# A change to a kernel

A Trainium2 kernel in raw Bass. Each change is traced through the code before it is run; then its result is given, and at the end why.

## The inputs

From the reference program:

~~~python
kernel_name = 'mk_xattn_seq_d4_seqx_r4_6b6b76'
~~~

The reference program's inputs, by name, type and shape:

~~~text
x: float32 [32, 128, 512]
ctx_2048: float32 [32, 128, 512]
mask_Bx1xSxS2_ff0: float32 [32, 1, 128, 128]
mask_BxS2_bf1: bool [32, 128]
L0_xattn_Wq: float32 [512, 512]
L0_xattn_bq: float32 [512]
L0_xattn_Wk: float32 [512, 128]
L0_xattn_bk: float32 [128]
L0_xattn_Wv: float32 [512, 128]
L0_xattn_bv: float32 [128]
L0_xattn_Wo: float32 [512, 512]
L0_xattn_bo: float32 [512]
L0_xattn_gamma: float32 [512]
L0_xattn_beta: float32 [512]
L1_xattn_Wg: float32 [64, 128]
L1_xattn_bg: float32 [64]
L1_xattn_Wtheta: float32 [64, 128]
L1_xattn_btheta: float32 [64]
L1_xattn_Wphi: float32 [64, 128]
L1_xattn_bphi: float32 [64]
L1_xattn_Wz: float32 [128, 64]
L1_xattn_bz: float32 [128]
L1_xattn_gamma: float32 [128]
L1_xattn_beta: float32 [128]
L2_xattn_ln1_w: float32 [512]
L2_xattn_ln1_b: float32 [512]
L2_xattn_ln2_w: float32 [512]
L2_xattn_ln2_b: float32 [512]
L2_xattn_maa_x: float32 [512]
L2_xattn_maa_w1: float32 [512, 160]
L2_xattn_maa_w2: float32 [5, 32, 512]
L2_xattn_maa_stack: float32 [1, 5, 512]
L2_xattn_time_decay: float32 [512]
L2_xattn_td_w1: float32 [512, 64]
L2_xattn_td_w2: float32 [64, 512]
L2_xattn_u: float32 [32, 16, 1]
L2_xattn_Wr: float32 [512, 512]
L2_xattn_Wk: float32 [512, 512]
L2_xattn_Wv: float32 [512, 512]
L2_xattn_Wg: float32 [512, 512]
L2_xattn_Wo: float32 [512, 512]
L2_xattn_gn_w: float32 [512]
L2_xattn_gn_b: float32 [512]
L2_xattn_ffn_maa_k: float32 [512]
L2_xattn_ffn_maa_r: float32 [512]
L2_xattn_Wfk: float32 [512, 512]
L2_xattn_Wfr: float32 [512, 512]
L2_xattn_Wfv: float32 [512, 512]
L3_xattn_ln1_w: float32 [512]
L3_xattn_ln1_b: float32 [512]
L3_xattn_q_w: float32 [512, 512]
L3_xattn_q_b: float32 [512]
L3_xattn_k_w: float32 [512, 512]
L3_xattn_k_b: float32 [512]
L3_xattn_v_w: float32 [512, 512]
L3_xattn_v_b: float32 [512]
L3_xattn_cproj_w: float32 [512, 512]
L3_xattn_cproj_b: float32 [512]
L3_xattn_ln2_w: float32 [512]
L3_xattn_ln2_b: float32 [512]
L3_xattn_fc_w: float32 [512, 2048]
L3_xattn_fc_b: float32 [2048]
L3_xattn_proj_w: float32 [2048, 512]
L3_xattn_proj_b: float32 [512]
~~~

## The kernel

This version passes the check below. Parts that the changes do not touch are left out, as marked.

~~~python
from contextlib import ExitStack
import numpy as np
import concourse.bass as bass
from concourse import mybir
F32 = mybir.dt.float32
U32 = mybir.dt.uint32
U8 = mybir.dt.uint8
ALU = mybir.AluOpType
ACT = mybir.ActivationFunctionType
AX = mybir.AxisListType
B, T, D = 32, 128, 512
P = 128
KC = D // P
G = 4
NG = B // G
TOK = G * T
# ... lines 17 to 25 left out
    def __init__(self, reg, mult=1, add=0):
        self.reg, self.mult, self.add = reg, mult, add
# ... lines 28 to 31 left out
    def exists(self):
        return self.reg is not None or self.add >= 0
class Signal:
    def __init__(self, sem, per):
        self.sem, self.per, self.seen = sem, per, 0
    def up(self, n=1):
        self.seen += n
        return self.sem, n
    def __call__(self, turn, k):
        turn = turn if isinstance(turn, Turn) else Turn(turn)
# ... lines 42 to 46 left out
    def before(self, turn, k=None):
        turn = turn if isinstance(turn, Turn) else Turn(turn)
        return self(turn + -1, self.per if k is None else k)
class Ring:
    def __init__(self, items, filled, emptied, banks=RING):
        assert len(items) % banks == 0, len(items)
        self.at = {name: n for n, (name, _) in enumerate(items)}
        self.who = [who for _, who in items]
        self.filled, self.emptied, self.banks = filled, emptied, banks
        self.nth = [self.who[:n + 1].count(w) for n, w in enumerate(self.who)]
    def bank(self, *name):
        return self.at[name] % self.banks
    def ready(self, turn, name, moved=()):
# ... lines 60 to 65 left out
    def full(self, turn, *name):
        return self.filled(turn, self.at[name] + 1)
    def full_before(self, turn, *name):
        return self.filled.before(turn, self.at[name] + 1)
    def out(self, turn, *name):
        n = self.at[name]
        return self.emptied[self.who[n]](turn, self.nth[n])
# ... lines 73 to 76 left out
    def ready(self, turn, name, moved=()):
        return super().ready(turn + self.lag[name[0]], name, moved)
    def full(self, turn, *name):
        return super().full(turn + self.lag[name[0]], *name)
    def out(self, turn, *name):
        return super().out(turn + self.lag[name[0]], *name)
def vec_column(name):
    at = VECS.index(name)
    wide = VECS.index("L3_xattn_fc_b")
    return KC * at if at <= wide else KC * wide + 4 * D // P
def phase_a(nc, dram, stats, kept):
    G = 2
    N = B // G
    TOK = G * T
    NH, KVH, HD = 32, 8, 16
    RH = NH // 2
    WIDE = 2 * HD
    NR = 2 * G
    CI = 64
    SLOTS = [
# ... lines 97 to 103 left out
    ITEMS = {}
    for s in OFF:
# ... lines 106 to 111 left out
        elif s[0] in "qky" or s[:2] == "wy":
            ITEMS[s] = [((s,), "act")]
        elif s[:2] == "pv" or s[0] in "ov":
            ITEMS[s] = [((s,), "dve")]
        else:
            ITEMS[s] = []
    with ExitStack() as ctx:
# ... lines 119 to 125 stand in the diff
        wk, wv = sb("wk", [P, KC, P]), sb("wv", [P, KC, P])
        wgT, wthT, wphT, wzT = sb("wgT", [P, CI]), sb("wthT", [P, 2 * CI]), sb("wphT", [P, 2 * CI]), sb("wzT", [2 * CI, P])
        vec, bk, ci, bz = sb("vec", [P, KC]), sb("bk", [P, 1]), sb("ci", [2 * CI, 2]), sb("bz", [P, 1])
        rows, ident = sb("rows", [P, 3 * D + P + CI]), sb("ident", [P, P])
        bo, gamma, beta = rows[:, 0:D], rows[:, D:2 * D], rows[:, 2 * D:3 * D]
        bv, bg = rows[:, 3 * D:3 * D + P], rows[:, 3 * D + P:]
        half, ones = sb("half", [P, 1]), sb("ones", [P, 3 * HD])
# ... lines 133 to 137 left out
        S, probsT = pair("S", [P, RH, T]), pair("probsT", [P, RH, T])
        negmax = pair("negmax", [P, RH])
        rec, attT = sb("rec", [P, 2 * T]), pair("attT", [P, KC, T])
        bn, mv = pair("bn", [P, 6]), pair("mv", [P, 2])
        veps, rstd = pair("veps", [P, 1]), pair("rstd", [P, 1])
# ... lines 143 to 148 left out
        pR = ctx.enter_context(nc.psum_tensor("a_pR", [P, RING, 512], F32))
        items = [item for slot in SLOTS for s, _ in slot for item in ITEMS[s]]
        OFF.update({name + g: OFF["th" + g] for name in ("gx", "ph") for g in "01"})
        emptied = {w: sig("emptied_" + w, [i[1] for i in items].count(w)) for w in ("act", "dve")}
        ring = Ring(items, sig("filled", len(items)), emptied)
        loaded_w, loaded_rest, held = sig("loaded_w", 0), sig("loaded_rest", 0), sig("held", 0)
        x_loaded, c_loaded, mask_loaded, k_loaded = sig("x_loaded", 16), sig("c_loaded", 16), sig("mask_loaded", 16), sig("k_loaded", 16 * 32)
# ... lines 156 to 159 left out
        scored, masked, max_found, shifted = (sig(n, NR) for n in ("scored", "masked", "max_found", "shifted"))
        den_inverted = sig("den_inverted", NR)
        xb_ready, var_ready, rstd_ready, whitened, scaled, x1_ready = ([sig(n + str(g), 1) for g in range(G)] for n in
# ... lines 163 to 166 left out
        signals = [ring.filled, emptied["act"], emptied["dve"], x_loaded, c_loaded, mask_loaded, k_loaded, scored, masked, max_found, shifted,
# ... lines 168 to 176 left out
        def full(j, *name):
            return ring.full(when(j, name), *name)
        def out(j, *name):
            return ring.out(when(j, name), *name)
        def take(eng, j, *name):
            eng.wait_ge(*full(j, *name))
            return pR[:, ring.bank(*name), :]
        def run(eng, step, skip):
# ... lines 185 to 198 left out
        def skipped(eng, who):
            def skip(at, s):
                mine = [name for name, w in ITEMS[s] if who in (None, w)]
                if mine:
                    n = ring.at[mine[0]]
                    for name in mine if who is None else ():
                        for free in ring.ready(at, name):
                            eng.wait_ge(*free)
                    eng.wait_ge(*(ring.filled(at, n) if who is None else emptied[who](at, ring.nth[n] - 1)))
                    eng.sem_inc(*(ring.filled if who is None else emptied[who]).up(len(mine)))
            return skip
# ... lines 210 to 213 left out
            def wait(value):
                sp.wait_ge(*value)
                sp.sem_inc(held.sem, 1)
# ... lines 217 to 318 left out
            def fill(j, *name, moved=()):
                for wait in ring.ready(when(j, name), name, moved):
                    pe.wait_ge(*wait)
                return pR[:, ring.bank(*name), :]
# ... lines 323 to 341 left out
            def turned(j, s, n):
                pe.wait_ge(*shifted(j, n + 1))
                for b in range(2):
                    bank = fill(j, s, b)
                    for i in range(4):
                        mm = nc.tensor.transpose(bank[:, i * T:i * T + T], S[n % 2][:, 8 * (s[1] == "b") + 4 * b + i, :], ident[:, :])
                    mm.then_inc(*ring.filled.up())
# ... lines 349 to 625 left out
def phase_b(nc, dram, norm, kept):
    G = 2
    N = B // G
    TOK = G * T
    NH, HD = 32, 16
# ... lines 631 to 633 left out
    SLOTS = len(LEVELS) + 2
    STEPS = G * SLOTS
    DM, DD = 32, 64
    LORA = ["k", "w", "v", "r", "g"]
    PAIRS = {"a": ("m0", "m1"), "b": ("m2", "m3")}
    LAG = {"p": 1, "l": 0, "f": -1, "e": -2}
# ... lines 640 to 666 left out
        who = "dve" if name[0] in "mgo" and name != "gn" or name[:2] == "fv" else "act"
# ... lines 668 to 673 left out
    items = [item for kind, step in table for item in fills(kind, step)]
# ... lines 675 to 677 left out
    OUT_SLOTS = 6
# ... lines 679 to 681 left out
        left = {g: {"K": list(range(KC)), "V": list(range(GC))} for g in range(first, first + groups)}
        order = []
        for turn in turns:
# ... lines 685 to 696 left out
    GC, NEARLY = 4, 3
# ... lines 698 to 700 left out
    with ExitStack() as ctx:
        def sb(name, shape, dt=F32):
            return ctx.enter_context(nc.sbuf_tensor("b_" + name, shape, dt))
        def sig(name, per):
            return Signal(ctx.enter_context(nc.semaphore("b_" + name)), per)
        def pair(name, shape, dt=F32):
            return [sb(name + str(i), shape, dt) for i in range(2)]
        W = {n: kept[n] if n in kept else sb("w" + n, [P, KC, D]) for n in ("Wk", "Wv", "Wr", "Wg", "Wo", "Wfk", "Wfr", "Wfv")}
        w1, w2a, w2b = sb("w1", [P, KC, 5 * DM]), sb("w2a", [P, D]), sb("w2b", [G * DM, D])
# ... lines 710 to 712 left out
        half = sb("half", [P, 1])
        state = sb("state", [P, B, 2, KC])
        def col(name, c, j=0):
            at = vec_column(name) + KC * j + c
            return vec[:, at:at + 1]
# ... lines 718 to 727 left out
        usum, s0 = pair("usum", [P, G, NH]), pair("s0", [P, KC, G, HD])
        R, A = sb("R", [P, 2, KC, T]), sb("A", [P, NH, T])
# ... lines 730 to 734 left out
        bn, mv = [sb("bn0", [P, G, 6]), sb("bn1", [P, G, 6])], [sb("mv0", [P, G, 2]), sb("mv1", [P, G, 2])]
        veps, rstd = [sb("veps0", [P, G]), sb("veps1", [P, G])], [sb("rstd0", [P, G]), sb("rstd1", [P, G])]
# ... lines 737 to 747 left out
        pR = ctx.enter_context(nc.psum_tensor("b_pR", [P, RING, 512], F32))
        def ring_of(name, items, banks=2):
# ... lines 750 to 753 left out
        y_loaded, s0_loaded, stored = sig("y_loaded", 32), sig("s0_loaded", 16), sig("stored", 16 * G)
        R_, S_ = ring_of("r", items, banks=RING), ring_of("s", s_items, banks=1)
        wy_normed, x2_ready, x2_saved, x2_back = sig("wy_normed", G), sig("x2_ready", G), sig("x2_saved", 16), sig("x2_back", 16)
        var_ready, rstd_ready, xn_ready, first_set, shifted = ([sig(n + str(i), k) for i in range(2)] for n, k in
                                                               (("var", 1), ("rstd", 1), ("xn", G), ("first", 1), ("shifted", 1)))
# ... lines 759 to 769 left out
        signals = [loaded_w, loaded_k, loaded_v, loaded_f, consts, held, y_loaded, s0_loaded, stored, wy_normed, x2_ready, x2_saved, x2_back, u0_ready, xm_ready, m4_half, decay_ready, tanh_g,
                   ruk_ready, masks_set, r_split, r_moved, k_moved, w_paired, r_joined, s0_spread, own_ready, gn_centred, gn_squared, gn_var, gn_root, gn_ready,
                   z_ready, xk_ready, xr_ready, squared, x4_ready, gn_step] + ln_step + var_ready + rstd_ready + xn_ready + first_set + shifted
        for ring in (R_, S_):
# ... lines 774 to 799 left out
        def fill(pe, ring, psum, turn, *name, moved=()):
            for wait in ring.ready(turn, name, moved):
                pe.wait_ge(*wait)
            return psum[:, ring.bank(*name), :]
        def take(eng, ring, psum, turn, *name):
            eng.wait_ge(*ring.full(turn, *name))
            return psum[:, ring.bank(*name), :]
# ... lines 807 to 818 left out
        def run(eng, scan, project, finish, who="", unit=None):
# ... lines 820 to 867 left out
            def wait(value):
                sp.wait_ge(*value)
                sp.sem_inc(held.sem, 1)
# ... lines 871 to 889 left out
            def store(i):
                for g in range(G):
                    wait(x4_ready(i, g + 1))
                    sp.dma_start(dram["x4"][bass.ds(i.times(G, g), 1), :, :].rearrange("b t d -> t (b d)"), x2[:, g, :])\
                        .then_inc(*stored.up(16))
# ... lines 895 to 908 left out
                for tile, src in ((W["Wv"], dram["x4"][0:GC, :, :].rearrange("b t d -> t b d")), (W["Wg"], dram["L3_xattn_q_w"].rearrange("(k p) n -> p k n", p=P)),
                                  (W["Wk"], dram["k"][0, :, :, :]), (W["Wr"], dram["v"][0:GC, :, :].rearrange("b t d -> t b d")),
                                  (wyg, dram["rows_c"][:, D:].rearrange("p (g d) -> p g d", g=2))):
# ... lines 912 to 1027 left out
            def turned(ring, psum, i, name, src):
                for h in range(2):
                    bank = fill(pe, ring, psum, i, name, h)
                    for m in range(2):
                        for g in range(G):
                            mm = nc.tensor.transpose(bank[:, (m * G + g) * T:(m * G + g + 1) * T],
                                                     src[:, g, (2 * h + m) * P:(2 * h + m + 1) * P], ident[:, :])
                    mm.then_inc(*ring.filled.up())
# ... lines 1036 to 1503 left out
        def _(pool):
# ... lines 1505 to 1515 left out
            def project(i, par, s):
# ... lines 1517 to 1522 left out
                elif s[0] in PAIRS and s != "b0" or s == "m4":
                    for name, h in [("m4", 0), ("m4", 1)] if s == "m4" else [(m, int(s[1])) for m in PAIRS[s[0]]]:
                        j = int(name[1])
                        pool.wait_ge(*(m4_half(i, 1) if (name, h) == ("m4", 0) else R_.out(i, name, h)))
                        part = xm[j][:, 2 * h:2 * h + 2, :].rearrange("p k (g t) -> p (k g) t", g=G)
# ... lines 1528 to 1534 left out
            def pair_totals(i, par):
                for h in LEVELS[:-1]:
                    if h == 1:
                        pairs = wT[par][:, :, :].rearrange("p c (g n two) -> p c g n two", g=G, two=2)
                        dst = Wh[:, 0:W_at[4]].rearrange("p (g c n) -> p c g n", g=G, c=KC)
# ... lines 1540 to 1584 left out
            run(pool, scan, project, finish)
        wrong = {s.sem.name: (s.per, s.seen) for s in signals if s.per and s.seen % s.per}
        assert not wrong, wrong
def phase_c(nc, dram, kept):
# ... lines 1589 to 1610 stand in the diff
        def sb(name, shape, dt=F32):
            return ctx.enter_context(nc.sbuf_tensor("c_" + name, shape, dt))
        def sig(name, per):
            return Signal(ctx.enter_context(nc.semaphore("c_" + name)), per)
        def pair(name, shape):
            return [sb(name + str(i), shape) for i in range(2)]
        W = {"q_w": kept["Wg"], "cproj_w": sb("cproj_w", [P, KC, D])}
        fc_w, proj_w = sb("fc_w", [P, KC, 4 * D]), sb("proj_w", [P, FC, D])
# ... lines 1619 to 1636 stand in the diff
        k_loaded, v_loaded, mask_loaded = sig("k_loaded", 16), sig("v_loaded", 16), sig("mask_loaded", 16)
# ... lines 1638 to 1646 stand in the diff
        def col(name, c):
            at = vec_column(name) + c
            return vec[:, at:at + 1]
        def when(j, name):
            return j + (1 - LAG[name[0]])
        def full(j, *name):
            return ring.full(when(j, name), *name)
        def out(j, *name):
            return ring.out(when(j, name), *name)
        def take(eng, j, *name):
            eng.wait_ge(*full(j, *name))
            return pR[:, ring.bank(*name), :]
        def run(eng, step, skip):
            def turn(i, static):
                for s in TABLE:
                    if not static or 0 <= i.add + LAG[s] < NG:
                        step(i + LAG[s], s, int(s[1:]) if s[1:].isdigit() else 0)
                    else:
                        skip(i + 1, s)
            turn(Turn(None, add=-1), True)
# ... lines 1667 to 1683 stand in the diff
                sp.sem_inc(s.sem, s.per)
            def wait(value):
                sp.wait_ge(*value)
                sp.sem_inc(held.sem, 1)
# ... lines 1688 to 1691 left out
            def load_v(j):
                if (j + -1).exists():
                    wait(full(j + -1, "p%d" % (NU - 1)))
                sp.dma_start(v_tm[:, :, :], v_v[:, bass.ds(j.times(G), G), :]).then_inc(*v_loaded.up(16))
            def load_mask(j):
                sp.dma_start(mask_u8[:, :], m_v[:, bass.ds(j.times(TOK), TOK)]).then_inc(*mask_loaded.up(16))
# ... lines 1698 to 1704 stand in the diff
            def turn(i, static):
                def has(j):
# ... lines 1707 to 1720 stand in the diff
                        wait(res_ready(i + 1, g + 1))
                        load_rows(i + 2, g)
            for ready in x_loaded + [k_loaded, v_loaded]:
                sp.sem_inc(*ready.up(16))
# ... lines 1725 to 1736 left out
        def _(pe):
            def fill(j, *name, needs=()):
                at, n = when(j, name), ring.at[name] - RING
                last = {ring.who[n]: (at if n >= 0 else at + -1, ring.nth[n])}
                for other in needs:
                    turn, n = when(j, other), ring.at[other]
                    who, per = ring.who[n], emptied[ring.who[n]].per
                    if who not in last or turn.add * per + ring.nth[n] > last[who][0].add * per + last[who][1]:
                        last[who] = (turn, ring.nth[n])
                for who, (turn, nth) in last.items():
                    pe.wait_ge(*emptied[who](turn, nth))
                return pR[:, ring.bank(*name), :]
            def turned(j, s, src):
                for c in range(KC):
                    bank = fill(j, s, c)
                    for g in range(G):
                        mm = nc.tensor.transpose(bank[:, g * T:g * T + T], src[:, g, c * P:c * P + P], ident[:, :])
                    mm.then_inc(*ring.filled.up())
            def linear(j, s, w, at, src, moved):
                bank = fill(j, s, needs=[(moved, KC - 1)])
                for c in range(KC):
                    mm = nc.tensor.matmul(bank, w[:, c, at * P:at * P + P], src[:, c, :], start=(c == 0), stop=(c == KC - 1))
                mm.then_inc(*ring.filled.up())
# ... lines 1760 to 1769 stand in the diff
                    c, pair_ = divmod(n, 2)
                    if n == 0:
                        pe.wait_ge(*k_loaded(j, 16))
                    pe.wait_ge(*(masked(j, n) if n else masked.before(j)))
# ... lines 1774 to 1788 left out
                elif s[0] == "p":
                    c, pair_ = divmod(n, 2)
# ... lines 1791 to 1802 left out
                elif s[0] == "o":
                    pe.wait_ge(loaded_att.sem, loaded_att.seen)
                    bank = fill(j, s, needs=[("p%d" % (NU - 2 + n // 2),)])
                    for c in range(KC):
                        mm = nc.tensor.matmul(bank, attT[:, c, n * T:n * T + T], W["cproj_w"][:, c, :], start=(c == 0), stop=(c == KC - 1))
# ... lines 1808 to 1821 stand in the diff
                bank = take(act, j, *name)
                nc.scalar.activation(dst, bank, func, **kw).then_inc(*emptied["act"].up())
            def step(j, s, n):
                if s[0] == "q":
                    act.wait_ge(*(scored(j, 2 * n - 2) if n >= 2 else scored.before(j)))
# ... lines 1827 to 1833 stand in the diff
                elif s[0] == "t":
                    if n >= 2:
                        act.wait_ge(*full(j, "p%d" % (n - 2)))
                    elif (j + -1).exists():
# ... lines 1838 to 1851 stand in the diff
            def statistics(j, which, g):
                k = 2 * (which * G + g)
                nc.vector.bn_stats(bn[:, g, :], x[:, g, :]).then_inc(*stats_step.up())
                dve.wait_ge(*stats_step(j, k + 1))
                dve.sem_inc(held.sem, 1)
                nc.vector.bn_aggr(mv[:, g, :], bn[:, g, :]).then_inc(*stats_step.up())
                dve.wait_ge(*stats_step(j, k + 2))
# ... lines 1859 to 1872 stand in the diff
                    nc.vector.tensor_scalar(limit[:, :], mask_u8[:, :], 2.0, -1.0, ALU.mult, ALU.add).then_inc(*limit_sign.up())
                    dve.wait_ge(*limit_sign(j, 1))
                    nc.vector.tensor_scalar(limit[:, :], limit[:, :], FMAX, None, ALU.mult).then_inc(*limit_ready.up())
                elif s[0] == "s":
                    pair_ = n % 2
# ... lines 1878 to 1884 left out
                    nc.vector.scalar_tensor_tensor(out=S[n % 2][:, :, :].rearrange("p (r b) t -> p r (b t)", b=2), in0=pS[:, :, at],
                                                   scalar=float(np.float32(1) / np.sqrt(HD).astype(np.float32)),
                                                   in1=limit[:, at].unsqueeze(1).to_broadcast([P, P // HD, 2 * T]), op0=ALU.mult, op1=ALU.min)\
                        .then_inc(*masked.up())
                    dve.wait_ge(*masked(j, n + 1))
# ... lines 1890 to 1904 stand in the diff
                    nc.vector.tensor_tensor(x[:, n, :], x[:, n, :], bank, ALU.add).then_inc(*emptied["dve"].up())
# ... lines 1906 to 1922 stand in the diff
            pool.wait_ge(consts.sem, 1)
            def deviation(j, which, g):
                pool.wait_ge(*var_ready(j, which * G + g + 1))
                nc.gpsimd.tensor_tensor(rstd[:, g:g + 1], veps[:, g:g + 1], half[:, 0:1], ALU.pow).then_inc(*rstd_ready.up())
            def step(j, s, n):
# ... lines 1928 to 1932 left out
                elif s == "w1":
                    for g in range(G):
                        deviation(j, 0, g)
                    pool.wait_ge(*whitened(j, G))
                    nc.gpsimd.tensor_tensor(x[:, :, :], x[:, :, :], cproj_b.unsqueeze(1).to_broadcast([P, G, D]), ALU.add).then_inc(*xb_ready.up())
                elif s[0] == "s":
                    pool.wait_ge(*max_found(j, n + 1))
                    nc.gpsimd.tensor_tensor(S[n % 2][:, :, :], S[n % 2][:, :, :], negmax[n % 2][:, :].unsqueeze(2).to_broadcast([P, UH, T]), ALU.add)\
# ... lines 1941 to 1954 stand in the diff
            sp.dma_start(par[:, :], dram["L1_affine"]).then_inc(loaded, 16)
        @block.gpsimd
        def _(pool):
            pool.wait_ge(var_ready, 2)
            nc.gpsimd.tensor_tensor(rstd[:, :], mv[:, 1:2], half[:, :], ALU.pow).then_inc(rstd_ready, 1)
        @block.vector
        def _(dve):
# ... lines 1962 to 1967 left out
            nc.vector.tensor_tensor(norm[:, 0:1], rstd[:, :], par[:, 0:1], ALU.mult).then_inc(step, 1)
            dve.wait_ge(step, 2)
            nc.vector.tensor_tensor(mv[:, 0:1], mv[:, 0:1], norm[:, 0:1], ALU.mult).then_inc(step, 1)
            dve.wait_ge(step, 3)
            nc.vector.tensor_tensor(norm[:, 1:2], par[:, 1:2], mv[:, 0:1], ALU.subtract).then_inc(step, 1)
# ... lines 1973 to 1988 stand in the diff
    a = {n: np.asarray(v) for n, v in inputs.items()}
    out = {n: a[n] for n in ("x", "ctx_2048", "mask_Bx1xSxS2_ff0", "L0_xattn_Wq", "L0_xattn_Wk", "L0_xattn_Wv", "L0_xattn_Wo",
# ... lines 1991 to 2014 left out
def kernel(**inputs):
# ... lines 2016 to 2019 left out
    dram = {n: nc.dram_tensor(n, v.shape, mybir.dt.from_np(v.dtype), kind="ExternalInput").ap() for n, v in arrays.items()}
    for n in ("x1", "wy", "x4"):
        dram[n] = nc.dram_tensor("mid_" + n, (B, T, D), F32, kind="Internal").ap()
    dram["out"] = nc.dram_tensor("out", (B, T, D), F32, kind="ExternalOutput").ap()
    program(nc, dram)
    return run(nc, [arrays], core_ids=[0]).results[0]["out"]
~~~

## The check

Each version is built for the chip and then run in the instruction-level simulator with its race detector on. The run must end, and the outputs must be finite and agree with the reference within bounds. A version can fail by a data race, a semaphore race, a deadlock, NaN or inf, wrong values, a read of memory that it has not written, or a refusal by the build. The simulator fills memory that was never written with NaN and refuses most reads of bytes that still belong to an earlier tile.

## Change 1, to the kernel above

~~~diff
--- before.py
+++ after.py
@@ -119,7 +119,7 @@
         def sb(name, shape, dt=F32):
             return ctx.enter_context(nc.sbuf_tensor("a_" + name, shape, dt))
         def sig(name, per):
-            return Signal(ctx.enter_context(nc.semaphore("a_" + name)), per)
+            return Signal(nc.alloc_semaphore(name="a_" + name), per)
         def pair(name, shape):
             return [sb(name + str(i), shape) for i in range(2)]
         wq, wo = sb("wq", [P, KC, D]), sb("wo", [P, KC, D])
@@ -1589,22 +1589,28 @@
     NH, HD = 16, 32
     FC = 4 * D // P
     NU = 2 * KC
+    NF, HALF = FC // 2, TOK // 2
     UH = 2 * (P // HD)
     VEC0 = vec_column("L3_xattn_ln1_w")
-    TABLE = """F0 hb w1 F1 F2 F3 n1 R0 q0 R1 q1 s0 R2 s1 R3 F4 t0 s2 F5 t1 p0 s3 F6 F7 t2 p1
-               q2 R4 s4 R5 t3 p2 s5 q3 R6 R7 t4 p3 s6 F8 F9 t5 p4 s7 F10 F11 t6 p5 R8 R9 t7 p6 R10 p7 R11
-               F12 o0 F13 o1 F14 o2 F15 o3 R12 w2 R13 n2 R14 R15""".split()
-    LAG = {s: 0 if s[0] in "FRh" else 1 for s in TABLE}
+    TABLE = """F0 hb w1 f0 F1 g2 G1 f1 n1 g3 G2 F2 q0 f2 G3 q1 s0 F3 s1 f3 g4 G4 H0 t0 s2 R0 p0 r0 g5 t1 s3 R1 p1 r1 U1
+               q2 F4 t2 f4 G5 g6 s4 p2 q3 F5 t3 f5 G6 g7 s5 p3 H1 R2 s6 r2 t4 p4 R3 s7 r3 U2 t5 p5 F6 t6 f6 G7 p6 F7 t7 f7 g0 p7
+               H2 R4 o0 r4 o1 R5 o2 r5 U3 o3 H3 w2 G0 g1 R6 r6 n2 T0 R7 r7 U0""".split()
+    LAG = {s: 0 if s[0] in "FfRrHhgGU" else 1 for s in TABLE}
+    LAG.update({s: 1 for s in ("g0", "g1", "G0", "U0")})
     ITEMS = {}
     for s in TABLE:
         if s in ("n1", "n2"):
             ITEMS[s] = [((s, c), "act") for c in range(KC)]
         elif s[0] == "t":
             ITEMS[s] = [((s, b), "act") for b in range(2)]
-        elif s[0] in "qF":
+        elif s[0] == "q":
             ITEMS[s] = [((s,), "act")]
-        elif s[0] in "poR":
+        elif s[0] in "po":
             ITEMS[s] = [((s,), "dve")]
+        elif s[0] == "F":
+            ITEMS[s] = [((s, 0), "fc_sum"), ((s, 1), "fc_pair")]
+        elif s[0] == "R":
+            ITEMS[s] = [((s, 0), "proj_sum"), ((s, 1), "proj_pair")]
         else:
             ITEMS[s] = []
     with ExitStack() as ctx:
@@ -1619,18 +1625,21 @@
         vec, ident = kept["vec"], kept["ident"]
         rows = kept["wyg"][:, :, :].rearrange("p g d -> p (g d)")
         cproj_b, proj_b = (rows[:, i * D:i * D + D] for i in range(2))
-        half, ones = sb("half", [P, 1]), sb("ones", [P, HD])
-        x, res, c_xn = kept["Wv"], sb("res", [P, G, D]), sb("c_xn", [P, G, D])
+        small, ones = sb("small", [P, 2 * G + 1]), sb("ones", [P, HD])
+        veps, rstd, half = small[:, 0:G], small[:, G:2 * G], small[:, 2 * G:]
+        x, res = kept["Wv"], sb("res", [P, G, D])
         xT1, xT2, attT, kT, qT, v_tm = (kept[n] for n in ("Wfk", "Wfr", "Wfv", "Wk", "x1g", "Wr"))
         S, probsT, fcT = pair("S", [P, UH, T]), pair("probsT", [P, UH, T]), pair("fcT", [P, KC, TOK])
         mask_u8, limit = sb("mask_u8", [P, G * T], U8), sb("limit", [P, G * T])
-        negmax, rec = pair("negmax", [P, UH]), sb("rec", [P, 2 * T])
+        negmax = pair("negmax", [P, UH])
+        fc_s, fc_s4 = pair("fc_s", [P, 3, 2, P]), sb("fc_s4", [P, 2, P])
+        ln_t, proj_t, hid_s = sb("ln_t", [P, 3, 2, HALF]), sb("proj_t", [P, 4, 2, HALF]), sb("hid_s", [P, 3, 2, HALF])
+        proj_u = sb("proj_u", [P, HALF])
         bn, mv = sb("bn", [P, G, 6]), sb("mv", [P, G, 2])
-        veps, rstd = sb("veps", [P, G]), sb("rstd", [P, G])
         pS = ctx.enter_context(nc.psum_tensor("c_pS", [P, 4, 512], F32))
         pR = ctx.enter_context(nc.psum_tensor("c_pR", [P, RING, 512], F32))
         items = [item for s in TABLE for item in ITEMS[s]]
-        emptied = {w: sig("emptied_" + w, [i[1] for i in items].count(w)) for w in ("act", "dve")}
+        emptied = {w: sig("emptied_" + w, [i[1] for i in items].count(w)) for w in ("act", "dve", "fc_sum", "fc_pair", "proj_sum", "proj_pair")}
         ring = Ring(items, sig("filled", len(items)), emptied)
         loaded_att, loaded_mlp, held = sig("loaded_att", 0), sig("loaded_mlp", 0), sig("held", 0)
         consts, ones_set = sig("consts", 0), sig("ones_set", 0)
@@ -1638,9 +1647,14 @@
         x_loaded, stored = ([sig(n + str(g), 16) for g in range(G)] for n in ("x_loaded", "stored"))
         limit_sign, limit_ready, xb_ready, res_ready = sig("limit_sign", 1), sig("limit_ready", 1), sig("xb_ready", 1), sig("res_ready", G)
         scored, masked, max_found, shifted, den_inverted = (sig(n, NU) for n in ("scored", "masked", "max_found", "shifted", "den_inverted"))
+        fc_s_step, fc_s_ready, fc_s4_ready = sig("fc_s_step", 2 * NF), sig("fc_s_ready", NF), sig("fc_s4_ready", NF)
+        ln_t_step, proj_t_step, hid_s_step = sig("ln_t_step", 4), sig("proj_t_step", 4 * 4), sig("hid_s_step", 4 * 4)
+        fc_step, fc_done, gelu_done = sig("fc_step", 3 * NF), sig("fc_done", NF), sig("gelu_done", 2 * NF)
+        proj_step, proj_done = sig("proj_step", 5 * NF), sig("proj_done", NF)
         stats_step, var_ready, rstd_ready, whitened = sig("stats_step", 4 * G), sig("var_ready", 2 * G), sig("rstd_ready", 2 * G), sig("whitened", 2 * G)
-        signals = [ring.filled, emptied["act"], emptied["dve"], k_loaded, v_loaded, mask_loaded, limit_sign, limit_ready, xb_ready, res_ready, scored, masked,
-                   max_found, shifted, den_inverted, stats_step, var_ready, rstd_ready, whitened] + x_loaded + stored
+        signals = [ring.filled, fc_s_step, fc_s_ready, fc_s4_ready, ln_t_step, proj_t_step, hid_s_step, fc_step, fc_done, gelu_done, proj_step, proj_done,
+                   k_loaded, v_loaded, mask_loaded, limit_sign, limit_ready, xb_ready, res_ready, scored, masked,
+                   max_found, shifted, den_inverted, stats_step, var_ready, rstd_ready, whitened] + x_loaded + stored + list(emptied.values())
         x_v, v_v = dram["x4"].rearrange("b t d -> t b d"), dram["v"].rearrange("b t d -> t b d")
         m_v = dram["mask_rows"].rearrange("p b t -> p (b t)")
         block = ctx.enter_context(nc.Block())
@@ -1667,17 +1681,24 @@
             with eng.Fori(0, NG - 1) as reg:
                 turn(Turn(reg), False)
             turn(Turn(None, add=NG - 1), True)
-        def skipped(eng, who):
+        def skipped(eng, *whos):
             def skip(at, s):
-                mine = [name for name, w in ITEMS[s] if who in (None, w)]
-                if mine:
-                    n = ring.at[mine[0]]
-                    for name in mine if who is None else ():
+                for name, w in ITEMS[s]:
+                    if not whos:
                         for free in ring.ready(at, name):
                             eng.wait_ge(*free)
-                    eng.wait_ge(*(ring.filled(at, n) if who is None else emptied[who](at, ring.nth[n] - 1)))
-                    eng.sem_inc(*(ring.filled if who is None else emptied[who]).up(len(mine)))
+                        eng.wait_ge(*ring.filled(at, ring.at[name]))
+                        eng.sem_inc(*ring.filled.up())
+                    elif w in whos:
+                        eng.wait_ge(*emptied[w](at, ring.nth[ring.at[name]] - 1))
+                        eng.sem_inc(*emptied[w].up())
             return skip
+        def fc_halves(n):
+            return tuple(fc_w[:, 2 * k:2 * k + 2, n * P:n * P + P] for k in range(2))
+        def part_of(u):
+            return fcT[u // 2 % 2][:, 2 * (u % 2):2 * (u % 2) + 2, :].rearrange("p m n -> p (m n)")
+        def hid_quarter(part, k, h):
+            return fcT[part % 2][:, 2 * k:2 * k + 2, h * HALF:h * HALF + HALF]
         @block.sync
         def _(sp):
             for s in signals:
@@ -1698,7 +1719,8 @@
             def load_rows(j, g):
                 sp.dma_start(x[:, g, :], x_v[:, bass.ds(j.times(G, g), 1), :].rearrange("t b d -> t (b d)")).then_inc(*x_loaded[g].up(16))
             def store(j, g):
-                wait(out(j, "R%d" % (3 * G + g)))
+                for bank in range(2):
+                    wait(out(j, "R%d" % (NF - 2 + g % 2), bank))
                 sp.dma_start(dram["out"][bass.ds(j.times(G, g), 1), :, :].rearrange("b t d -> t (b d)"), res[:, g, :]).then_inc(*stored[g].up(16))
             def weight(signal, tile, name):
                 sp.dma_start(tile[:, :, :], dram["L3_xattn_" + name].rearrange("(k p) n -> p k n", p=P)).then_inc(*signal.up(16))
@@ -1707,14 +1729,14 @@
                     return not static or 0 <= j.add < NG
                 if has(i):
                     store(i, 0)
-                    store(i, 1)
+                    store(i, 2)
                 if has(i + 2):
                     load_k(i + 2)
                     load_v(i + 2)
                     wait(limit_sign(i + 1, 1))
                     load_mask(i + 2)
                 if has(i):
-                    store(i, 2)
+                    store(i, 1)
                     store(i, 3)
                 if has(i + 2):
                     for g in range(G):
@@ -1760,10 +1782,10 @@
             def step(j, s, n):
                 if s == "n1":
                     pe.wait_ge(*whitened(j, G))
-                    turned(j, s, c_xn)
+                    turned(j, s, attT)
                 elif s == "n2":
                     pe.wait_ge(*whitened(j, 2 * G))
-                    turned(j, s, c_xn)
+                    turned(j, s, xT1)
                 elif s[0] == "q":
                     linear(j, s, W["q_w"], n, xT1, "n1")
                 elif s[0] == "s":
@@ -1808,14 +1830,56 @@
                     mm.then_inc(*ring.filled.up())
                 elif s[0] == "F":
                     pe.wait_ge(loaded_mlp.sem, loaded_mlp.seen)
-                    linear(j, s, fc_w, n, xT2, "n2")
+                    fc_products(j, s, n)
+                elif s[0] == "f":
+                    fc_sums(j, n)
                 elif s[0] == "R":
-                    part, g = divmod(n, G)
-                    bank = fill(j, s, needs=[("F%d" % (KC * part + KC - 1),)])
-                    for m in range(KC):
-                        mm = nc.tensor.matmul(bank, fcT[part % 2][:, m, g * T:g * T + T], proj_w[:, KC * part + m, :], start=(m == 0), stop=(m == KC - 1))
-                    mm.then_inc(*ring.filled.up())
-            run(pe, step, skipped(pe, None))
+                    proj_products(j, s, n)
+                elif s[0] == "r":
+                    proj_sums(j, n)
+            def product(bank, at, w, src, start=False, stop=False):
+                for k in range(2):
+                    mm = nc.tensor.matmul(bank[:, at * HALF:at * HALF + HALF], w[:, k, :], src[:, k, :], start=start and k == 0, stop=stop and k == 1,
+                                          skip_group_check=True)
+                return mm
+            def fc_products(j, s, u):
+                first, second = fill(j, s, 0), fill(j, s, 1)
+                left, turn = fc_halves(2 * u)[0], fc_s[u % 2]
+                pe.wait_ge(*ln_t_step(j, 4))
+                product(first, 0, left, xT2[:, 0:2, 0:HALF], start=True)
+                pe.wait_ge(*fc_s_ready(j, u + 1))
+                product(first, 1, turn[:, 1, :, :], ln_t[:, 1, :, :], stop=True).then_inc(*ring.filled.up())
+                product(second, 0, turn[:, 0, :, :], ln_t[:, 0, :, :], start=True)
+                product(second, 1, turn[:, 2, :, :], xT2[:, 0:2, HALF:], stop=True).then_inc(*ring.filled.up())
+            def fc_sums(j, u):
+                s = "F%d" % u
+                first, second = (pR[:, ring.bank(s, b), :] for b in range(2))
+                pe.wait_ge(*fc_s4_ready(j, u + 1))
+                pe.wait_ge(*fc_step(j, 3 * u + 1))
+                product(second, 0, fc_s4, xT2[:, 2:4, HALF:])
+                product(second, 1, fc_halves(2 * u + 1)[1], ln_t[:, 2, :, :], stop=True)
+                pe.wait_ge(*fc_step(j, 3 * u + 3))
+                product(first, 0, fc_halves(2 * u)[1], xT2[:, 2:4, 0:HALF], stop=True).then_inc(*fc_done.up())
+            def proj_products(j, s, v):
+                first, second = fill(j, s, 0), fill(j, s, 1)
+                part, g = divmod(v, 2)
+                own = slice(g * T, g * T + T)
+                pe.wait_ge(*hid_s_step(j, 4 * part + 4))
+                pe.wait_ge(*proj_t_step(j, 4 * part + 4))
+                product(first, 0, hid_quarter(part, 0, 0)[:, :, own], proj_w[:, KC * part:KC * part + 2, 0:HALF], start=True)
+                product(first, 1, hid_s[:, 1, :, own], proj_t[:, 1, :, :], stop=True).then_inc(*ring.filled.up())
+                product(second, 0, hid_s[:, 0, :, own], proj_t[:, 0, :, :], start=True)
+                product(second, 1, hid_quarter(part, 0, 1)[:, :, own], proj_t[:, 2, :, :], stop=True).then_inc(*ring.filled.up())
+            def proj_sums(j, v):
+                s = "R%d" % v
+                first, second = (pR[:, ring.bank(s, b), :] for b in range(2))
+                part, g = divmod(v, 2)
+                own = slice(g * T, g * T + T)
+                pe.wait_ge(*proj_step(j, 5 * v + 3))
+                product(second, 0, hid_s[:, 2, :, own], proj_w[:, KC * part + 2:KC * part + 4, HALF:])
+                product(second, 1, hid_quarter(part, 1, 1)[:, :, own], proj_t[:, 3, :, :], stop=True)
+                product(first, 0, hid_quarter(part, 1, 0)[:, :, own], proj_w[:, KC * part + 2:KC * part + 4, 0:HALF], stop=True).then_inc(*proj_done.up())
+            run(pe, step, skipped(pe))
         @block.scalar
         def _(act):
             def drain(j, dst, *name, func=ACT.Identity, **kw):
@@ -1827,7 +1891,7 @@
                     drain(j, qT[:, n % 2, :], s, bias=col("L3_xattn_q_b", n))
                 elif s in ("n1", "n2"):
                     if (j + -1).exists():
-                        act.wait_ge(*(full(j + -1, "q3") if s == "n1" else full(j + -1, "F15")))
+                        act.wait_ge(*(full(j + -1, "n2", KC - 1) if s == "n1" else fc_done(j + -1, NF)))
                     ln, dst = ("L3_xattn_ln1_", xT1) if s == "n1" else ("L3_xattn_ln2_", xT2)
                     for c in range(KC):
                         drain(j, dst[:, c, :], s, c, bias=col(ln + "b", c), scale=col(ln + "w", c))
@@ -1838,14 +1902,16 @@
                         act.wait_ge(*full(j + -1, "p%d" % (n + NU - 2)))
                     for b in range(2):
                         drain(j, probsT[n % 2][:, 4 * b:4 * b + 4, :].rearrange("p h t -> p (h t)"), s, b, func=ACT.Exp)
-                elif s[0] == "F":
-                    part = n // KC
-                    if part >= 2:
-                        act.wait_ge(*full(j, "R%d" % (G * (part - 1) - 1)))
-                    elif (j + -1).exists():
-                        act.wait_ge(*full(j + -1, "R%d" % (G * (part + 3) - 1)))
-                    drain(j, fcT[part % 2][:, n % KC, :], s, func=ACT.Gelu_apprx_tanh, bias=col("L3_xattn_fc_b", n))
-            run(act, step, skipped(act, "act"))
+                elif s[0] == "f":
+                    part = part_of(n)
+                    bank = pR[:, ring.bank("F%d" % n, 0), :]
+                    def gelu(src, lo, hi, chunk):
+                        return nc.scalar.activation(part[:, lo * HALF:hi * HALF], src, ACT.Gelu_apprx_tanh, bias=col("L3_xattn_fc_b", 2 * n + chunk))
+                    act.wait_ge(*out(j, "F%d" % n, 1))
+                    gelu(bank[:, 0:HALF], 0, 1, 0).then_inc(*emptied["fc_sum"].up())
+                    gelu(part[:, HALF:2 * HALF], 1, 2, 0).then_inc(*gelu_done.up())
+                    gelu(part[:, 2 * HALF:], 2, 4, 1).then_inc(*gelu_done.up())
+            run(act, step, skipped(act, "act", "fc_sum"))
         @block.vector
         def _(dve):
             nc.vector.memset(half[:, :], -0.5).then_inc(*consts.up())
@@ -1859,14 +1925,14 @@
                 nc.vector.tensor_scalar(veps[:, g:g + 1], mv[:, g, 1:2], 1e-5, None, ALU.add).then_inc(*var_ready.up())
             def whiten(j, which, g):
                 dve.wait_ge(*rstd_ready(j, which * G + g + 1))
-                nc.vector.tensor_scalar(c_xn[:, g, :], x[:, g, :], mv[:, g, 0:1], rstd[:, g:g + 1], ALU.subtract, ALU.mult).then_inc(*whitened.up())
+                nc.vector.tensor_scalar((xT1 if which else attT)[:, g, :], x[:, g, :], mv[:, g, 0:1], rstd[:, g:g + 1], ALU.subtract, ALU.mult).then_inc(*whitened.up())
             def step(j, s, n):
                 if s == "w1":
                     for g in range(G):
                         dve.wait_ge(*x_loaded[g](j, 16))
                         statistics(j, 0, g)
                     if (j + -1).exists():
-                        dve.wait_ge(*full(j + -1, "n2", KC - 1))
+                        dve.wait_ge(*full(j + -1, "o3"))
                     for g in range(G):
                         whiten(j, 0, g)
                     dve.wait_ge(*mask_loaded(j, 16))
@@ -1890,15 +1956,12 @@
                     nc.vector.tensor_reduce(negmax[n % 2][:, :], S[n % 2][:, :, :], AX.X, ALU.max, negate=True).then_inc(*max_found.up())
                 elif s[0] == "p":
                     c, pair_ = divmod(n, 2)
-                    if n:
-                        dve.wait_ge(*out(j, "p%d" % (n - 1)))
-                    elif (j + -1).exists():
-                        dve.wait_ge(*full(j + -1, "o3"))
-                    bank = take(dve, j, s)
-                    nc.vector.reciprocal(rec[:, :], bank[:, 2 * T:4 * T]).then_inc(*den_inverted.up())
+                    if n == 0:
+                        dve.wait_ge(*full(j, "n1", KC - 1))
+                    bank, dst = take(dve, j, s), attT[:, c, 2 * pair_ * T:2 * pair_ * T + 2 * T]
+                    nc.vector.reciprocal(dst, bank[:, 2 * T:4 * T]).then_inc(*den_inverted.up())
                     dve.wait_ge(*den_inverted(j, n + 1))
-                    nc.vector.tensor_tensor(attT[:, c, 2 * pair_ * T:2 * pair_ * T + 2 * T], bank[:, 0:2 * T], rec[:, :], ALU.mult)\
-                        .then_inc(*emptied["dve"].up())
+                    nc.vector.tensor_tensor(dst, dst, bank[:, 0:2 * T], ALU.mult).then_inc(*emptied["dve"].up())
                 elif s[0] == "o":
                     dve.wait_ge(*xb_ready(j, 1))
                     bank = take(dve, j, s)
@@ -1906,17 +1969,82 @@
                     dve.wait_ge(*out(j, s))
                     statistics(j, 1, n)
                     if n == 0:
-                        dve.wait_ge(*full(j, "n1", KC - 1))
+                        dve.wait_ge(*full(j, "q3"))
                     else:
                         whiten(j, 1, n - 1)
                 elif s == "w2":
                     whiten(j, 1, G - 1)
-                elif s[0] == "R":
-                    part, g = divmod(n, G)
-                    dve.wait_ge(*(out(j, "R%d" % (n - G)) if part else res_ready(j, g + 1)))
-                    bank = take(dve, j, s)
-                    nc.vector.tensor_tensor(res[:, g, :], res[:, g, :], bank, ALU.add).then_inc(*emptied["dve"].up())
-            run(dve, step, skipped(dve, "dve"))
+                elif s == "T0":
+                    if (j + -1).exists():
+                        dve.wait_ge(*fc_done(j + -1, NF))
+                    dve.wait_ge(*out(j, "n2", KC - 1))
+                    (b11, b12), (b21, b22) = ([xT2[:, 2 * k:2 * k + 2, h * HALF:h * HALF + HALF] for h in range(2)] for k in range(2))
+                    nc.vector.tensor_tensor(ln_t[:, 0, :, :], b12, b11, ALU.subtract).then_inc(*ln_t_step.up())
+                    dve.wait_ge(*ln_t_step(j, 1))
+                    nc.vector.tensor_tensor(ln_t[:, 1, :, :], b22, ln_t[:, 0, :, :], ALU.subtract).then_inc(*ln_t_step.up())
+                    nc.vector.tensor_tensor(b12, b22, b12, ALU.subtract).then_inc(*ln_t_step.up())
+                    dve.wait_ge(*ln_t_step(j, 2))
+                    nc.vector.tensor_tensor(ln_t[:, 2, :, :], b21, ln_t[:, 1, :, :], ALU.subtract).then_inc(*ln_t_step.up())
+                elif s[0] == "H":
+                    (a11, a21), (a12, a22) = ([hid_quarter(n, k, h) for h in range(2)] for k in range(2))
+                    dve.wait_ge(*gelu_done(j, 4 * n + 4))
+                    if n:
+                        dve.wait_ge(*proj_done(j, 2 * n))
+                    elif (j + -1).exists():
+                        dve.wait_ge(*proj_done(j + -1, NF))
+                    nc.vector.tensor_tensor(hid_s[:, 0, :, :], a21, a22, ALU.add).then_inc(*hid_s_step.up())
+                    dve.wait_ge(*hid_s_step(j, 4 * n + 1))
+                    nc.vector.tensor_tensor(hid_s[:, 1, :, :], hid_s[:, 0, :, :], a11, ALU.subtract).then_inc(*hid_s_step.up())
+                    nc.vector.tensor_tensor(a21, a11, a21, ALU.subtract).then_inc(*hid_s_step.up())
+                    dve.wait_ge(*hid_s_step(j, 4 * n + 2))
+                    nc.vector.tensor_tensor(hid_s[:, 2, :, :], a12, hid_s[:, 1, :, :], ALU.subtract).then_inc(*hid_s_step.up())
+                elif s[0] == "F":
+                    part, step_ = part_of(n), 3 * n
+                    if n >= 4:
+                        dve.wait_ge(*proj_done(j, 2 * (n // 2) - 2))
+                    elif (j + -1).exists():
+                        dve.wait_ge(*proj_done(j + -1, 2 * (n // 2) + 6))
+                    dve.wait_ge(*full(j, s, 0))
+                    first = pR[:, ring.bank(s, 0), :]
+                    second = take(dve, j, s, 1)
+                    corner = part[:, 3 * HALF:]
+                    common = part[:, 2 * HALF:3 * HALF]
+                    nc.vector.tensor_reduce(corner, second.rearrange("p (a n) -> p n a", a=2), AX.X, ALU.add).then_inc(*fc_step.up())
+                    nc.vector.tensor_reduce(common, first.rearrange("p (a n) -> p n a", a=2), AX.X, ALU.add).then_inc(*fc_step.up())
+                    dve.wait_ge(*fc_step(j, step_ + 2))
+                    nc.vector.tensor_tensor(corner, corner, common, ALU.add).then_inc(*fc_step.up())
+                elif s[0] == "f":
+                    second, part = pR[:, ring.bank("F%d" % n, 1), :], part_of(n)
+                    dve.wait_ge(*fc_step(j, 3 * n + 3))
+                    dve.wait_ge(*fc_done(j, n + 1))
+                    common = part[:, 2 * HALF:3 * HALF]
+                    nc.vector.tensor_tensor(part[:, HALF:2 * HALF], common, second[:, 0:HALF], ALU.add)
+                    nc.vector.tensor_tensor(common, common, second[:, HALF:], ALU.add).then_inc(*emptied["fc_pair"].up())
+                elif s[0] in "Rr":
+                    v, g = n, n % 2
+                    first, second = (pR[:, ring.bank("R%d" % v, b), :] for b in range(2))
+                    blocks = res[:, :, :].rearrange("p g (a n) -> p (g a) n", a=2)
+                    left, corner = blocks[:, 2 * g, :], blocks[:, 2 * g + 5, :]
+                    middle = blocks[:, 2 * g + 1:2 * g + 5:3, :]
+                    if s[0] == "R":
+                        if v >= 2:
+                            dve.wait_ge(*out(j, "R%d" % (v - 2), 0))
+                        else:
+                            dve.wait_ge(*res_ready(j, g + 3))
+                        dve.wait_ge(*full(j, s, 1))
+                        nc.vector.tensor_reduce(proj_u[:, :], first.rearrange("p (a n) -> p n a", a=2), AX.X, ALU.add).then_inc(*proj_step.up())
+                        nc.vector.tensor_tensor(corner, corner, second[:, 0:HALF], ALU.add).then_inc(*proj_step.up())
+                        dve.wait_ge(*proj_step(j, 5 * v + 2))
+                        nc.vector.tensor_tensor(corner, corner, second[:, HALF:], ALU.add).then_inc(*proj_step.up())
+                        dve.wait_ge(*proj_step(j, 5 * v + 1))
+                        nc.vector.tensor_tensor(middle, middle, proj_u[:, :].unsqueeze(1).to_broadcast([P, 2, HALF]), ALU.add).then_inc(*proj_step.up())
+                        dve.wait_ge(*proj_step(j, 5 * v + 3))
+                        nc.vector.tensor_tensor(corner, corner, proj_u[:, :], ALU.add).then_inc(*proj_step.up())
+                    else:
+                        dve.wait_ge(*proj_done(j, v + 1))
+                        nc.vector.tensor_tensor(middle, middle, second.rearrange("p (a n) -> p a n", a=2), ALU.add).then_inc(*emptied["proj_pair"].up())
+                        nc.vector.tensor_tensor(left, left, first[:, 0:HALF], ALU.add).then_inc(*emptied["proj_sum"].up())
+            run(dve, step, skipped(dve, "dve", "fc_pair", "proj_pair", "proj_sum"))
         @block.gpsimd
         def _(pool):
             nc.gpsimd.memset(ones[:, :], 1.0).then_inc(*ones_set.up())
@@ -1941,14 +2069,52 @@
                         .then_inc(*shifted.up())
                 elif s[0] == "o":
                     deviation(j, 1, n)
+                elif s[0] == "g":
+                    (a11, a12), (a21, a22) = fc_halves(2 * n), fc_halves(2 * n + 1)
+                    pool.wait_ge(loaded_mlp.sem, loaded_mlp.seen)
+                    if n >= 2:
+                        pool.wait_ge(*full(j, "F%d" % (n - 2), 1))
+                    elif (j + -1).exists():
+                        pool.wait_ge(*full(j + -1, "F%d" % (n + NF - 2), 1))
+                    if n:
+                        pool.wait_ge(*fc_s4_ready(j, n - 1))
+                    elif (j + -1).exists():
+                        pool.wait_ge(*fc_s4_ready(j + -1, NF - 1))
+                    s1, s2, s3 = (fc_s[n % 2][:, k, :, :] for k in range(3))
+                    nc.gpsimd.tensor_tensor(s1, a21, a22, ALU.add).then_inc(*fc_s_step.up())
+                    nc.gpsimd.tensor_tensor(s3, a11, a21, ALU.subtract).then_inc(*fc_s_step.up())
+                    pool.wait_ge(*fc_s_step(j, 2 * n + 1))
+                    nc.gpsimd.tensor_tensor(s2, s1, a11, ALU.subtract).then_inc(*fc_s_ready.up())
+                elif s[0] == "G":
+                    pool.wait_ge(*fc_s_ready(j, n + 1))
+                    if n:
+                        pool.wait_ge(*fc_done(j, n))
+                    elif (j + -1).exists():
+                        pool.wait_ge(*fc_done(j + -1, NF))
+                    nc.gpsimd.tensor_tensor(fc_s4[:, :, :], fc_halves(2 * n)[1], fc_s[n % 2][:, 1, :, :], ALU.subtract).then_inc(*fc_s4_ready.up())
+                elif s[0] == "U":
+                    (b11, b12), (b21, b22) = ([proj_w[:, KC * n + 2 * k:KC * n + 2 * k + 2, h * HALF:h * HALF + HALF] for h in range(2)] for k in range(2))
+                    t1, t2, t3, t4 = (proj_t[:, k, :, :] for k in range(4))
+                    pool.wait_ge(loaded_mlp.sem, loaded_mlp.seen)
+                    if n:
+                        pool.wait_ge(*proj_done(j, 2 * n))
+                    elif (j + -1).exists():
+                        pool.wait_ge(*proj_done(j + -1, NF))
+                    nc.gpsimd.tensor_tensor(t1, b12, b11, ALU.subtract).then_inc(*proj_t_step.up())
+                    nc.gpsimd.tensor_tensor(t3, b22, b12, ALU.subtract).then_inc(*proj_t_step.up())
+                    pool.wait_ge(*proj_t_step(j, 4 * n + 1))
+                    nc.gpsimd.tensor_tensor(t2, b22, t1, ALU.subtract).then_inc(*proj_t_step.up())
+                    pool.wait_ge(*proj_t_step(j, 4 * n + 3))
+                    nc.gpsimd.tensor_tensor(t4, b21, t2, ALU.subtract).then_inc(*proj_t_step.up())
             run(pool, step, lambda at, s: None)
         wrong = {s.sem.name: (s.per, s.seen) for s in signals if s.per and s.seen % s.per}
         assert not wrong, wrong
-def phase_norm(nc, dram, stats, norm):
+def phase_norm(nc, dram, stats, norm, spent):
     with ExitStack() as ctx:
         par, mv = ctx.enter_context(nc.sbuf_tensor("n_par", [P, 2], F32)), ctx.enter_context(nc.sbuf_tensor("n_mv", [P, 2], F32))
         half, rstd = ctx.enter_context(nc.sbuf_tensor("n_half", [P, 1], F32)), ctx.enter_context(nc.sbuf_tensor("n_rstd", [P, 1], F32))
         loaded, var_ready, rstd_ready, step = (ctx.enter_context(nc.semaphore("n_" + n)) for n in ("loaded", "var", "rstd", "step"))
+        nc.clear_and_free_semaphores(spent)
         block = ctx.enter_context(nc.Block())
         @block.sync
         def _(sp):
@@ -1973,16 +2139,18 @@
             dve.wait_ge(step, 4)
 def program(nc, dram):
     with ExitStack() as ctx:
-        stats = ctx.enter_context(nc.sbuf_tensor("stats", [P, B * 6], F32))
         norm = ctx.enter_context(nc.sbuf_tensor("norm", [P, 2], F32))
         for n, shape in (("cT", (NG * 2, P, KC, TOK // 2)), ("k", (NG, P, KC, TOK)), ("v", (B, T, D))):
             dram[n] = nc.dram_tensor("mid_" + n, shape, F32, kind="Internal").ap()
         def tiles(names, shape):
             return {n: ctx.enter_context(nc.sbuf_tensor("s_" + n, shape, F32)) for n in names}
         kept = {**tiles(("Wfk", "Wfr", "Wfv"), [P, KC, D]), **tiles(("x1g", "wyg"), [P, 2, D])}
-        phase_a(nc, dram, stats, kept)
+        with nc.sbuf_tensor("stats", [P, B * 6], F32) as stats:
+            held_before = nc.snapshot_sems()
+            phase_a(nc, dram, stats, kept)
+            spent = nc.allocated_since(held_before)
+            phase_norm(nc, dram, stats, norm, spent)
         kept.update({**tiles(("Wk", "Wr", "Wv", "Wg"), [P, KC, D]), **tiles(("ident",), [P, P]), **tiles(("vec",), [P, dram["vecs"].shape[1]])})
-        phase_norm(nc, dram, stats, norm)
         phase_b(nc, dram, norm, kept)
         phase_c(nc, dram, kept)
 def _layout(inputs):
~~~

### Trace

1. The diff, in order.
   - `phase_a` `sig`: semaphores come from `nc.alloc_semaphore`, no longer from a context.
   - `phase_c` TABLE/LAG/ITEMS: F and R become 8 slots of two banks each. New slots are f, r, g, G, H, U and T0.
   - Tiles: `c_xn` and `rec` go. `fc_s`, `fc_s4`, `ln_t`, `proj_t`, `hid_s`, `proj_u` and `small` come. Signals are added for each but `small`.
   - `skipped` works per item. `store` waits on R6/R7, both banks.
   - PE: `fc_products`, `fc_sums`, `proj_products`, `proj_sums`.
   - ACT: gelu moves to f. DVE: T0, H, F, f, R, r; whitened rows go to `attT` and `xT1`. Pool: g, G, U.
   - `phase_norm` clears the spent semaphores; `stats` is scoped to phases a and norm.

2. Space in phase c, bytes per partition.
   - Kept: 8 (norm) + 24576 + 8192 + 32768 + 512 = 66056.
   - `cproj_w`, `fc_w`, `proj_w` (8192 + 32768 + 32768): 139784. `small` 36, `ones` 128, `res` 8192: 148140.
   - `S`, `probsT`, `fcT`: 180908. `mask_u8`, `limit`, `negmax`: 183532.
   - New tiles 6144 + 1024 + 6144 + 8192 + 6144 + 1024 = 28672: 212204. `bn`, `mv`: 212332.
   - The Trainium skill's SBUF page gives about 208 KiB usable. That leaves about 500 bytes for `vec`, or about 125 columns. Its width is in lines left out, so the margin is thin but not shown broken.

3. Ring. Items are n 8, t 16, q 4, p 8, o 4, F 16, R 16 = 72. The printed `fill` looks back RING items; with 8 banks and 4 taken by `pS`, that is 4.
   - F0 has items 0,1; F1 2,3; n1 4–7, freed by f0 and f1, which come earlier.
   - R0 has 16,17 after F3 (12,13), freed by f3. t1's item 20 reuses R0's first bank after r0.
   - p7 (55) follows F7 (51), freed by f7. n2 (66–69) follows o2, o3, R6 (64,65), freed by r6. F1 of the next turn follows R7, freed by r7.
   - Every predecessor is emptied by an earlier slot, so no cycle appears.

4. Do Pool's waits close a cycle?
   - G1 waits `fc_done(j, 1)` from f0, and precedes f1. g2 waits F0 full and `fc_s4_ready` 1 (G0).
   - g7 waits F5 and count 6 (G5). G7 waits `fc_done` 7 (f6).
   - g1 of the next turn waits `fc_s4_ready(j, 0)`, all eight of the turn before, so G7 has read `fc_s[1]`.
   - U1 waits `proj_done` 2 after r1; U0 waits 8 after r7. All point backwards.
   - s3 has no wait of its own; PE waits `fc_s_ready`, raised by the later s2 on the same FIFO cores, complete only when all eight cores are done.

5. Arithmetic.
   - `first` holds P1 and P6, `second` P5 and P7. `corner` gets P5+P7+P1+P6, which is C22.
   - The sums add S4·B22 to P5, A22·(B21−T2) to P7 and A12·B21 to P1.
   - `middle`, blocks 2g+1 and 2g+4, gets P1+P6 plus `second`, so C12 and C21. `left` gets C11. For g=1 the slice 3:7:3 gives 3 and 6. Correct.
   - Accumulation: the one `start=True` clears the bank's bits. The second half therefore overwrites at k=0 and adds at k=1, and later sums add. This agrees with the skill's PSUM page.

6. Reused buffers.
   - `attT` is written at w1 after `full(j-1, "o3")`, and by p0 after `full(j, "n1", 3)`.
   - `xT1` is rewritten after `full(j, "q3")`; ACT n1 then waits for n2's last transpose.
   - `xT2`: ACT waits `fc_done(j-1, 8)`, T0 waits the last n2 drain, and PE waits `ln_t_step` 4.
   - `fcT`: F4 waits `proj_done` 2, F0 waits 6 of the turn before, F2 waits 8. H waits `gelu_done` 4n+4. These close.

7. PSUM sharing. `fc_sums` writes `second` after `fc_step` 3u+1 and `first` after 3u+3; DVE's reads of each are done by then. `proj_sums` waits 5v+3, after all three reads of both banks. ACT reads `first` after `fc_pair`, itself after `fc_done`. Closed.

8. DVE against itself. In R the increments are 1 `proj_u`, 2 and 3 `corner`, 4 `middle`, 5 `corner`. The last wait in R is `proj_step(j, 5 * v + 3)`. In r: `dve.wait_ge(*proj_done(j, v + 1))`, then `middle` is read and rewritten. Does anything order that read after increment 4?
   - PE raises `proj_done` having waited only 5v+3. Counts 5v+4 and 5v+5 are awaited nowhere.
   - v=0: p0 stands between, and its `dve.wait_ge(*den_inverted(j, n + 1))` waits for a later DVE op, which covers it. p1 covers v=1. s6 and s7 (`masked`) cover v=2 and 3; o0 and o2 (`out(j, s)`) cover v=4 and 5.
   - v=6: the table has `R6 r6` adjacent. Counts 31 to 35 are raised; PE waits 33; r6 reads `middle`, written by 34. No wait covers it.
   - v=7: `R7 r7` is the same, with 39 unawaited and PE waiting 38.

9. The skill's VectorE page says the drain does not make a same-engine read after write safe, and that a semaphore or one intervening op removes the stale read. The fifth op stands between here, and PE's products take time, so values would likely be right. By semaphores, though, the pair is unordered. Slot f, by contrast, waits `fc_step(j, 3 * n + 3)` before reading `common`.

10. In f the first add carries no increment and the next overwrites `common`: a write after a read on a FIFO engine, with ACT waiting on the later op. That is weaker than step 8.

11. Semaphore clear. `spent` is cleared before `phase_norm`'s block and after `phase_a`'s block; phase b allocates after the norm block. What a block's exit orders is not printed, so nothing is claimed from it.

12. Ranking. The unordered read of `middle` at r6 and r7 is on every schedule and is the one printed gap, so a data race report is expected. Space is the next risk. If the detector accepts program order on DVE with an op between, the version would pass.

Verdict before the run: it fails with a data race (chance of passing: 42 in 100).

### Result

The version failed with a data race.

~~~text
RaceCondition: Single-core race (core 0)
READ(c_res) without proper synchronization with prior op WRITE(c_res) which is DVE instruction #2215, but this READ is only synchronized with DVE instructions through #2214.
Prior Instruction I-18112 : DVE TensorTensor wait:S[c_proj_step]>=R[DVE_tmp_18109] out=[dt.float32@c_res_set+256:[[2048, 128], [768, 2], [1, 256]]] in=[dt.float32@c_res_set+256:[[2048, 128], [768, 2], [1, 256]], dt.float32@c_proj_u_set:[[256, 128], [0, 2], [1, 256]]] op=AluOpType.add  update:S[c_proj_step]++1
Current Instruction I-18118 : DVE TensorTensor wait:S[c_proj_done]>=R[DVE_tmp_17908] out=[dt.float32@c_res_set+256:[[2048, 128], [768, 2], [1, 256]]] in=[dt.float32@c_res_set+256:[[2048, 128], [768, 2], [1, 256]], dt.float32@c_pR_set+512:[[2048, 128], [1, 512]]] op=AluOpType.add  update:S[c_emptied_proj_pair]++1
~~~

## Trying a fix

Step 8 found this fault. DVE #2215, I-18112, is the `middle` add raising count `5 * v + 4`; I-18118 is the r-slot read. `c_res_set+256` means even v, hence R6/r6. PE awaited only `5 * v + 3`, #2214. The added wait also mends r7.

~~~diff
--- before.py
+++ after.py
@@ -2042,4 +2042,5 @@
                         nc.vector.tensor_tensor(corner, corner, proj_u[:, :], ALU.add).then_inc(*proj_step.up())
                     else:
+                        dve.wait_ge(*proj_step(j, 5 * v + 4))
                         dve.wait_ge(*proj_done(j, v + 1))
                         nc.vector.tensor_tensor(middle, middle, second.rearrange("p (a n) -> p a n", a=2), ALU.add).then_inc(*emptied["proj_pair"].up())
~~~

Count `5 * v + 4` is raised by the `middle` add, already issued in slot R, so the wait orders the read at r6 and r7 and cannot deadlock. No tile, increment or total changes. `left` and `corner` are ordered through `out(j, "R%d" % (v - 2), 0)`. The first failure came in the loop, so r7, later turns, the final skipped turn and the values remain untested; these are the remaining risk. Chance of passing: 82 in 100.

The patched version passed the check.

The run confirms that the wait on `5 * v + 4` gives r the missing order, with finishing and values in bounds; the patched version was not run on a chip. It cures the fault at r0 to r7 and gives up no part of the change. `+256` alone shows only even v; the register operands of the waits put the report in the loop, where step 8's cover holds for r0, r2 and r4, so the pair is R6/r6. The forecast's ordering of `corner` fits v of 2 and more; R0 and R1 rest on `res_ready(j, g + 3)`.

## Why change 1 failed

The deciding rule comes from the message: program order on DVE alone does not order a read after a write. The VectorE page of the Trainium skill agrees. Before the change each R add from R4 on waited for `out(j, "R%d" % (n - G))`, the add before it on the same rows. A chip would likely be unharmed: that page measured one intervening DVE op as removing the stale read, and the fifth operation stands between.

The trace in hindsight. The forecast was right, and step 8 decided it: increments 31 to 35 for v=6, PE waiting for 33, `middle` at 34, nothing between `R6 r6`.

Step 8 is false in one part: its cover for v=0 to 5 holds only where p, s and o run. In `turn(Turn(None, add=NG - 1), True)` R and r run with lag 0 while the p, s and o slots, of lag 1, go to `skip`, which starts no DVE compute operation, so r0 to r5 are unordered there too. Step 12's "at r6 and r7" is too narrow for the same reason. The added wait stands in every r slot and covers these as well.

Step 2 rested on a width left out, and the build settles that the tiles fit. Step 11 left the clearing of `spent` open because the block's exit is not printed; the patched version keeps that clear and passes the check. Step 10's add without an increment also stands in the patched version, so the checker accepts it.

To carry over. When one DVE slot updates a tile in several counted steps and a later slot updates it again, compare the count the second slot inherits through another engine's wait with the count of the last write to the bytes it reads. Do this wherever no wait between the two slots covers that write or a later operation of the same engine, and also for turns in which the slots between them are skipped.
